# A change to a kernel

A Trainium2 kernel in Tile for eight cores. Each change is traced through the code before it is run; then its result is given, and at the end why.

## The inputs

From the reference program:

~~~python
kernel_name = 'mk_flamingo_gated_d2_seqx_r4_942aef'
~~~

The reference program's inputs, by name, type and shape, before any split over the cores:

~~~text
x: bfloat16 [64, 128, 256]
ctx_1024: bfloat16 [64, 128, 256]
g_xattn: bfloat16 [2]
g_ffn: bfloat16 [2]
L0_xattn_W_qkv: bfloat16 [256, 768]
L0_xattn_W_proj: bfloat16 [256, 256]
L0_xattn_b_proj: bfloat16 [256]
L0_ffn_router_w: bfloat16 [8, 256]
L0_ffn_w1: bfloat16 [8, 256, 1024]
L0_ffn_b1: bfloat16 [8, 1024]
L0_ffn_w2: bfloat16 [8, 1024, 256]
L0_ffn_b2: bfloat16 [8, 256]
L1_xattn_wq: bfloat16 [256, 256]
L1_xattn_wk: bfloat16 [256, 256]
L1_xattn_wv: bfloat16 [256, 256]
L1_xattn_wo: bfloat16 [256, 256]
L1_ffn_gate_W: bfloat16 [256, 4]
L1_ffn_gate_b: bfloat16 [4]
L1_ffn_W1: bfloat16 [4, 256, 256]
L1_ffn_b1: bfloat16 [4, 256]
L1_ffn_g1: bfloat16 [4, 256]
L1_ffn_be1: bfloat16 [4, 256]
L1_ffn_W2: bfloat16 [4, 256, 256]
L1_ffn_b2: bfloat16 [4, 256]
L1_ffn_g2: bfloat16 [4, 256]
L1_ffn_be2: bfloat16 [4, 256]
~~~

## The kernel

This version passes the check below.

~~~python
import numpy as np
from contextlib import ExitStack
from concourse import bass, mybir
BF = mybir.dt.bfloat16
HF = mybir.dt.float16
F32 = mybir.dt.float32
I32 = mybir.dt.int32
U32 = mybir.dt.uint32
ACT = mybir.ActivationFunctionType
OP = mybir.AluOpType
AX = mybir.AxisListType
ENG = mybir.EngineType
NB = 8
D = 256
H = 16
NE = 8
CAP = 1536.0
NX = 7
NT = NE + NX
NS = 5
FAST = True
def input_shard_spec():
    return {
        "x": (("core_a", "core_b", "hbm"), None, None),
        "ctx_1024": (("core_a", "core_b", "hbm"), None, None),
    }
def kernel(tc, ins, outs):
    nc = tc.nc
    out = outs[0][:, :, :]
    ins = {k: v[tuple(slice(None) for _ in v.shape)] for k, v in ins.items()}
    ctx = ExitStack()
    with ctx:
        _body(ctx, tc, nc, ins, out)
def _body(ctx, tc, nc, ins, out):
    V, S, G, T = nc.vector, nc.scalar, nc.gpsimd, nc.tensor
    cp = ctx.enter_context(tc.tile_pool(name="const", bufs=1))
    wk = ctx.enter_context(tc.tile_pool(name="work", bufs=2))
    w3 = ctx.enter_context(tc.tile_pool(name="work3", bufs=3))
    w1p = ctx.enter_context(tc.tile_pool(name="work1", bufs=1))
    sm = ctx.enter_context(tc.tile_pool(name="small", bufs=6))
    dr = ctx.enter_context(tc.tile_pool(name="dram", bufs=1, space=bass.MemoryType.DRAM))
    import ml_dtypes
    eye = np.eye(128, dtype=np.float32)
    cidb = nc.inline_tensor(eye.astype(ml_dtypes.bfloat16), name="c_identb")
    cidh = nc.inline_tensor(eye.astype(np.float16), name="c_identh")
    ctri = nc.inline_tensor(np.triu(np.ones((128, 128), np.float32), 1).astype(ml_dtypes.bfloat16), name="c_tri")
    clow = nc.inline_tensor(np.tril(np.ones((8, 8), np.float32), -1), name="c_low")
    ident = cp.tile([128, 128], BF, name="ident")
    identh = cp.tile([128, 128], HF, name="identh")
    tri = cp.tile([128, 128], BF, name="tri")
    cx = cp.tile([128, NB, D], BF, name="cx")
    xb = cp.tile([128, NB, D], BF, name="xb")
    wqkv = cp.tile([128, 2, 3 * D], BF, name="wqkv")
    cxr = ins["ctx_1024"].rearrange("b s d -> s b d")
    nc.sync.dma_start(out=ident[:], in_=cidb[:, :])
    nc.scalar.dma_start(out=xb[:], in_=ins["x"].rearrange("b s d -> s b d"))
    for i in range(2):
        nc.sync.dma_start(out=cx[:, 4 * i:4 * i + 4], in_=cxr[:, 4 * i:4 * i + 4])
    nc.sync.dma_start(out=wqkv[:], in_=ins["L0_xattn_W_qkv"].rearrange("(k p) n -> p k n", p=128))
    nc.scalar.dma_start(out=identh[:], in_=cidh[:, :])
    def load(shape, name, src, dt=BF, pool=cp):
        t = pool.tile(shape, dt, name=name)
        nc.sync.dma_start(out=t[:], in_=src)
        return t
    wp0 = load([128, 2, D], "wp0", ins["L0_xattn_W_proj"].rearrange("(k p) n -> p k n", p=128))
    gg = cp.tile([128, 4], BF, name="gg")
    nc.sync.dma_start(out=gg[:, 0:2], in_=ins["g_xattn"][None, :].to_broadcast([128, 2]))
    nc.sync.dma_start(out=gg[:, 2:4], in_=ins["g_ffn"][None, :].to_broadcast([128, 2]))
    def zrow(shape, name, rows_, src, pool=cp):
        t = pool.tile(shape, BF, name=name)
        V.memset(t[:], 0.0)
        nc.sync.dma_start(out=t[0:rows_, :], in_=src)
        return t
    brow = zrow([128, D], "brow", 1, ins["L0_xattn_b_proj"][None, :])
    rows = cp.tile([128, 128], BF, name="rows")
    V.memset(rows[:], 0.0)
    nc.sync.dma_start(out=rows[80:96, :], in_=ins["L0_ffn_router_w"].rearrange("e (m f) -> (e m) f", f=128))
    nc.sync.dma_start(out=rows[0:64, :], in_=ins["L0_ffn_b1"].rearrange("e (m f) -> (e m) f", f=128))
    nc.sync.dma_start(out=rows[64:72, :], in_=ins["L1_ffn_g1"].rearrange("e (m f) -> (e m) f", f=128))
    nc.sync.dma_start(out=rows[72:80, :], in_=ins["L1_ffn_be1"].rearrange("e (m f) -> (e m) f", f=128))
    nc.sync.dma_start(out=tri[:], in_=ctri[:, :])
    w4 = cp.tile([128, 4, 2, D], BF, name="w4")
    for i, n in enumerate(["wk", "wv", "wq", "wo"]):
        nc.sync.dma_start(out=w4[:, i], in_=ins["L1_xattn_" + n].rearrange("(k p) n -> p k n", p=128))
    pid = nc.sync.partition_id()
    lowm = cp.tile([128, 8], F32, name="lowm")
    nc.sync.dma_start(out=lowm[:], in_=clow[bass.ds(pid, 1), :].to_broadcast([128, 8]))
    ewx = ExitStack()
    ewp = ewx.enter_context(tc.tile_pool(name="expw", bufs=1))
    w1 = ewp.tile([128, NE, 2, 1024], BF, name="w1")
    w2 = ewp.tile([128, NE, 8, D], BF, name="w2")
    for e in range(NE):
        nc.sync.dma_start(out=w1[:, e], in_=ins["L0_ffn_w1"][e].rearrange("(k p) n -> p k n", p=128))
        nc.sync.dma_start(out=w2[:, e], in_=ins["L0_ffn_w2"][e].rearrange("(m p) n -> p m n", p=128))
    b2bc = load([128, NE * D], "b2bc", ins["L0_ffn_b2"].rearrange("(o e) f -> o (e f)", o=1).to_broadcast([128, NE * D]))
    gwt = load([128, 2, 4], "gwt", ins["L1_ffn_gate_W"].rearrange("(k p) n -> p k n", p=128))
    gbb = load([128, 4], "gbb", ins["L1_ffn_gate_b"][None, :].to_broadcast([128, 4]))
    xl_d = dr.tile([NB * 128, D], HF, name="xl_d")
    ys_d = dr.tile([NT * 128, D], HF, name="ys_d")
    ones = cp.tile([128, 128], BF, name="ones")
    V.memset(ones[:], 1.0)
    onesf = cp.tile([128, 1], F32, name="onesf")
    V.memset(onesf[:], 1.0)
    e0 = cp.tile([128, 128], HF, name="e0")
    V.memset(e0[:], 0.0)
    V.memset(e0[0:1, :], 1.0)
    nhalf = cp.tile([128, 8], F32, name="nhalf")
    V.memset(nhalf[:], -0.5)
    iot8 = cp.tile([128, 8], F32, name="iot8")
    G.iota(iot8[:], pattern=[[1, 8]], base=0, channel_multiplier=0, allow_small_or_imprecise_dtypes=True)
    iotl = cp.tile([128, 128], HF, name="iotl")
    G.iota(iotl[:], pattern=[[1, 128]], base=0, channel_multiplier=0, allow_small_or_imprecise_dtypes=True)
    iott = cp.tile([128, NT], F32, name="iott")
    G.iota(iott[:], pattern=[[1, NT]], base=0, channel_multiplier=0, allow_small_or_imprecise_dtypes=True)
    tokid = cp.tile([128, NB], F32, name="tokid")
    G.iota(tokid[:], pattern=[[128, NB]], base=0, channel_multiplier=1, allow_small_or_imprecise_dtypes=True)
    iotx = cp.tile([128, NX], F32, name="iotx")
    G.iota(iotx[:], pattern=[[1, NX]], base=0, channel_multiplier=0, allow_small_or_imprecise_dtypes=True)
    tg = cp.tile([128, 4], F32, name="tg")
    S.activation(tg[:], gg[:], ACT.Tanh)
    rTf = cp.tile([128, 128], F32, name="rTf")
    b1T, g1T, be1T = rTf[:, 0:64], rTf[:, 64:72], rTf[:, 72:80]
    rwT = cp.tile([128, 2, 8], BF, name="rwT")
    wpj = cp.tile([128, 2, 2, D], HF, name="wpj")
    brs = cp.tile([128, D], HF, name="brs")
    wq = cp.tile([128, 2, 2, 2, D], BF, name="wq")
    V.memset(wq[:, 0], 0.0)
    G.memset(wq[:, 1], 0.0)
    cxT = cp.tile([128, 2, NB * 128], HF, name="cxT")
    w4T = cp.tile([128, 4, 2, D], BF, name="w4T")
    kT = cp.tile([128, 2, 2, NB * 128], HF, name="kT")
    va = cp.tile([128, 2, NB, H, 17], HF, name="va")
    G.memset(va[:, :, :, :, 16:17], 1.0)
    X = cp.tile([128, NB, D], F32, name="X")
    Xs = [X]
    rds = cp.tile([128, 2, NB, H], F32, name="rds")
    xl = cp.tile([128, NB, D], HF, name="xl")
    L = cp.tile([128, NB, NE], F32, name="L")
    mx8 = cp.tile([128, NB, 8], F32, name="mx8")
    ix8 = cp.tile([128, NB, 8], U32, name="ix8")
    oh = cp.tile([128, NB, NE], BF, name="oh")
    ohs = cp.tile([128, NB + 1, NE], BF, name="ohs")
    V.memset(ohs[:, 0], 0.0)
    slf = cp.tile([128, NB], F32, name="slf")
    lof = cp.tile([128, NB], F32, name="lof")
    Am = cp.tile([128, NB, 128], HF, name="Am")
    def wq_prep(l, eng):
        for hf in range(2):
            for k in range(2):
                src = wqkv[:, k, 0:D] if l == 0 else w4T[:, 2, k]
                eng(wq[:, l, k, hf].rearrange("p (g c) -> p g c", c=32)[:, :, hf * 16:hf * 16 + 16],
                    src.rearrange("p (g c) -> p g c", c=32)[:, :, hf * 16:hf * 16 + 16])
    def k_prep(l, ps, g, c, eng):
        pk_ = ps.tile([128, 512], F32, name="pk", tag="kv")
        for k in range(2):
            lhs = wqkv[:, k, D + g * 128:D + (g + 1) * 128] if l == 0 else w4T[:, 0, k, g * 128:(g + 1) * 128]
            T.matmul(pk_[:], lhs, cxT[:, k, c * 512:(c + 1) * 512], start=(k == 0), stop=(k == 1))
        eng(kT[:, l, g, c * 512:(c + 1) * 512], pk_[:])
    def v_prep(l, ps, b, eng):
        pv = ps.tile([128, 2, D], F32, name="pv", tag="kv")
        for j in range(2):
            for k in range(2):
                rhs = wqkv[:, k, 2 * D:3 * D] if l == 0 else w4T[:, 1, k, :]
                T.matmul(pv[:, j], cxT[:, k, (b + j) * 128:(b + j + 1) * 128], rhs, start=(k == 0), stop=(k == 1))
        eng(va[:, l, b:b + 2, :, 0:16], pv[:].rearrange("p b (h d) -> p b h d", d=16))
    def tr2(ps, src, dst, eng):
        tp = ps.tile([128, 2, 128], HF, name="tp")
        for k in range(2):
            T.transpose(tp[:, k], src[:, k * 128:(k + 1) * 128], identh[:])
        eng(dst, tp[:])
    def rstd(rs, var):
        G.tensor_scalar_add(rs, var, 1e-5)
        G.tensor_tensor(rs, rs, nhalf[:, 0:rs.shape[-1]], OP.pow)
    def ln_stats(src_list, n):
        mv = sm.tile([128, n, 2], F32, name="mv%d" % n)
        for i, src in enumerate(src_list):
            st = sm.tile([128, 6], F32, name="st")
            V.bn_stats(st[:], src)
            V.bn_aggr(mv[:, i], st[:])
        rs = sm.tile([128, n], F32, name="rs%d" % n)
        rstd(rs[:], mv[:, :, 1])
        return mv, rs
    def a_xn(l, b, src, mv, rs):
        xn = wk.tile([128, D], HF, name="xn")
        V.tensor_scalar(xn[:], src, mv, rs, OP.subtract, OP.mult)
        return xn
    def a_xt(ps, xn):
        xnT = wk.tile([128, 2, 128], HF, name="xnT")
        tr2(ps, xn, xnT[:], V.tensor_copy)
        return xnT
    def a_q(l, ps, xnT):
        pq = ps.tile([128, 2, 2, 128], F32, name="pq")
        for hf in range(2):
            for g in range(2):
                for k in range(2):
                    T.matmul(pq[:, hf, g], wq[:, l, k, hf, g * 128:(g + 1) * 128], xnT[:, k], start=(k == 0), stop=(k == 1))
        qT = wk.tile([128, 2, 2, 128], HF, name="qT")
        S.copy(qT[:], pq[:])
        return qT
    def attn_q(l, ps, src, mv, rs):
        return a_q(l, ps, a_xt(ps, a_xn(l, 0, src, mv, rs)))
    def a_s(l, st_ps, b, qT, jp):
        bs = slice(b * 128, (b + 1) * 128)
        sps = st_ps.tile([128, 2, 2, 2, 128], F32, name="sps")
        for g in range(2):
            for jj in range(2):
                j = 2 * jp + jj
                r = slice(32 * j, 32 * j + 32)
                T.matmul(sps[:, jj, g], kT[r, l, g, bs], qT[r, :, g], start=True, stop=True)
        return sps
    def a_pv(ps, P, vb, rd):
        po = ps.tile([128, H, 17], F32, name="po")
        for j in range(4):
            for g in range(2):
                for hf in range(2):
                    h = g * 8 + j * 2 + hf
                    T.matmul(po[:, h], P[:, j, g, hf], vb[:, h], start=True, stop=True)
        V.reciprocal(rd, po[:, :, 16])
        on = wk.tile([128, H, 16], HF, name="on")
        V.tensor_tensor(on[:], po[:, :, 0:16], rd.unsqueeze(2).to_broadcast([128, H, 16]), OP.mult)
        return on
    def a_ot(ps, on):
        oT = wk.tile([128, 2, 128], HF, name="oT")
        tr2(ps, on[:].rearrange("p h d -> p (h d)"), oT[:], V.tensor_copy)
        return oT
    def a_py(l, ps, oT):
        py = ps.tile([128, D], F32, name="py")
        for k in range(2):
            T.matmul(py[:], oT[:, k], wpj[:, l, k], start=(k == 0), stop=(l == 1 and k == 1))
        if l == 0:
            T.matmul(py[:], e0[:], brs[:], start=False, stop=True)
        return py
    def attn_y(l, ps, on, src, dst):
        V.tensor_tensor(dst, a_py(l, ps, a_ot(ps, on))[:], src, OP.add)
    def attn_s_max(ps, st_ps, kb, qT):
        P = wk.tile([128, 4, 2, 2, 128], BF, name="P")
        for j in range(4):
            r = slice(32 * j, 32 * j + 32)
            sps = st_ps.tile([128, 2, 2, 128], F32, name="sps1")
            for g in range(2):
                for hf in range(2):
                    T.matmul(sps[:, g, hf], qT[r, hf, g], kb[r, g], start=True, stop=True)
            mx = sm.tile([128, 2, 2], F32, name="mx")
            V.tensor_reduce(mx[:], sps[:], AX.X, OP.max)
            sd = w1p.tile([128, 2, 2, 128], F32, name="sd")
            V.tensor_tensor(sd[:], sps[:], mx[:].unsqueeze(3).to_broadcast([128, 2, 2, 128]), OP.subtract)
            pr = w1p.tile([128, 2, 2, 128], BF, name="pr")
            S.activation(pr[:], sd[:], ACT.Exp, scale=0.25)
            for g in range(2):
                tp = ps.tile([128, 2, 128], BF, name="tpm")
                for hf in range(2):
                    T.transpose(tp[:, hf], pr[:, g, hf], ident[:])
                V.tensor_copy(P[:, j, g], tp[:])
        return P
    def attention_max(l, src):
        with ExitStack() as pp:
            ps = pp.enter_context(tc.tile_pool(name="psM%d" % l, bufs=1, space=bass.MemoryType.PSUM))
            st_ps = pp.enter_context(tc.tile_pool(name="psN%d" % l, bufs=2, space=bass.MemoryType.PSUM))
            flat = [t[:].rearrange("p b d -> p (b d)") for t in (src, Xs[l])]
            with tc.For_i(0, NB, 1) as b:
                xt = w1p.tile([128, D], F32, name="xt")
                kb = w1p.tile([128, 2, 128], HF, name="kb")
                vb = w1p.tile([128, H, 17], HF, name="vb")
                V.tensor_copy(xt[:], flat[0][:, bass.ds(b * 256, 256)])
                for g in range(2):
                    V.tensor_copy(kb[:, g], kT[:, l, g, bass.ds(b * 128, 128)])
                V.tensor_copy(vb[:].rearrange("p h d -> p (h d)"), va[:, l].rearrange("p b h d -> p (b h d)")[:, bass.ds(b * H * 17, H * 17)])
                mv, rs = ln_stats([xt[:]], 1)
                P = attn_s_max(ps, st_ps, kb, attn_q(l, ps, xt[:], mv[:, 0, 0:1], rs[:]))
                rd = sm.tile([128, H], F32, name="rd")
                yt = w1p.tile([128, D], F32, name="yt")
                attn_y(l, ps, a_pv(ps, P, vb, rd[:]), xt[:], yt[:])
                V.tensor_copy(flat[1][:, bass.ds(b * 256, 256)], yt[:])
    def unsafe_rows(l, ps):
        bad = cp.tile([128, NB * H], F32, name="bad%d" % l)
        nok = cp.tile([128, 1], F32, name="nok%d" % l)
        V.tensor_scalar(bad[:], rds[:, l].rearrange("p b h -> p (b h)"), 2.0 ** -100, None, OP.is_ge)
        V.scalar_tensor_tensor(bad[:], rds[:, l].rearrange("p b h -> p (b h)"), 2.0 ** 60, bad[:], OP.is_le, OP.mult, accum_out=nok[:])
        pn = ps.tile([1, 1], F32, name="pn", tag="py")
        T.matmul(pn[:], nok[:], onesf[:], start=True, stop=True)
        ni = cp.tile([1, 1], I32, name="ni%d" % l)
        V.tensor_scalar(ni[:], pn[:], -1.0, 128.0 * NB * H, OP.mult, OP.add)
        return ni
    def unsafe(ni):
        return nc.values_load(ni[0:1, 0:1], min_val=0, max_val=128 * NB * H) > 0
    pp = ExitStack()
    ps = pp.enter_context(tc.tile_pool(name="psA", bufs=2, space=bass.MemoryType.PSUM))
    for b in range(0, NB, 2):
        tp = ps.tile([128, 2, 256], BF, name="tpc")
        for j in range(2):
            for k in range(2):
                T.transpose(tp[:, k, j * 128:(j + 1) * 128], cx[:, b + j, k * 128:(k + 1) * 128], ident[:])
        (V.tensor_copy if b % 4 == 0 else S.copy)(cxT[:, :, b * 128:(b + 2) * 128], tp[:])
    wq_prep(0, V.tensor_copy)
    V.tensor_scalar_mul(wpj[:, 0], wp0[:], tg[:, 0:1])
    V.tensor_scalar_mul(brs[:], brow[:], tg[:, 0:1])
    mv0, rs0 = ln_stats([xb[:, b] for b in range(NB)], NB)
    for c in range(2):
        for g in range(2):
            k_prep(0, ps, g, c, V.tensor_copy if g == 0 else S.copy)
    for b in range(0, NB, 2):
        v_prep(0, ps, b, V.tensor_copy if b % 4 == 0 else S.copy)
    tp = ps.tile([128, 128], BF, name="tpr", tag="tpc")
    T.transpose(tp[:], rows[:], ident[:])
    V.tensor_copy(rTf[:], tp[:])
    V.tensor_copy(rwT[:], rTf[:, 80:96].rearrange("p (e m) -> p m e", m=2))
    pp.close()
    pp = ExitStack()
    ps = pp.enter_context(tc.tile_pool(name="psB", bufs=1, space=bass.MemoryType.PSUM, reuse_waits="tile"))
    st_ps = pp.enter_context(tc.tile_pool(name="psS", bufs=2, space=bass.MemoryType.PSUM, reuse_waits="tile"))
    class Router:
        def __init__(self):
            self.s, self.n, self.x, self.p = {}, {}, {}, {}
        def src(self, b):
            return X[:, b]
        def dst(self, b):
            return xl[:, b]
        def stat(self, b):
            self.s[b] = ln_stats([self.src(b)], 1)
        def nbias(self, b):
            mv, rs = self.s[b]
            self.n[b] = sm.tile([128, 1], F32, name="nb")
            V.scalar_tensor_tensor(self.n[b][:], mv[:, 0, 0:1], -1.0, rs[:], OP.mult, OP.mult)
        def norm(self, b):
            S.activation(self.dst(b), self.src(b), ACT.Identity, bias=self.n.pop(b)[:], scale=self.s.pop(b)[1][:])
            nc.sync.dma_start(out=xl_d[b * 128:(b + 1) * 128, :], in_=xl[:, b])
        def trans(self, b, ps):
            self.x[b] = wk.tile([128, 2, 128], HF, name="xlT")
            tr2(ps, xl[:, b], self.x[b][:], V.tensor_copy)
        def lin(self, b, ps):
            xlT = self.x.pop(b)
            pl = self.p[b] = ps.tile([128, NE], F32, name="pl", tag="py")
            for k in range(2):
                T.matmul(pl[:], xlT[:, k], rwT[:, k], start=(k == 0), stop=(k == 1))
            V.tensor_copy(L[:, b], pl[:])
        def arg(self, b):
            V.max(mx8[:, b], L[:, b])
            V.max_index(ix8[:, b], mx8[:, b], L[:, b])
            V.tensor_scalar(oh[:, b], iot8[:], ix8[:, b, 0:1], None, OP.is_equal)
        def pos(self, b, ps):
            pr = ps.tile([128, NE], F32, name="pr", tag="py")
            T.matmul(pr[:], tri[:], oh[:, b], start=True, stop=False)
            T.matmul(pr[:], ones[:], ohs[:, b], start=False, stop=True)
            V.tensor_tensor(ohs[:, b + 1], ohs[:, b], oh[:, b], OP.add)
            jk = sm.tile([128, NE], F32, name="jk")
            V.scalar_tensor_tensor(jk[:], pr[:], 1.0, oh[:, b], OP.mult, OP.mult, accum_out=slf[:, b:b + 1])
        def extra(self, b, ps):
            pass
        def all(self, ps):
            for b in range(NB):
                self.stat(b), self.nbias(b), self.norm(b), self.trans(b, ps), self.lin(b, ps), self.arg(b), self.pos(b, ps)
    def pipeline(l, srcs, prep, stats, R):
        xs_, xts, qs, s0, Ps, ons, ots, ms = {}, {}, {}, {}, {}, {}, {}, {}
        ok = lambda b: 0 <= b < NB
        flag = None
        def expo(b, jp, sps):
            if jp == 0:
                Ps[b] = wk.tile([128, 4, 2, 2, 128], BF, name="P")
            S.activation(Ps[b][:, 2 * jp:2 * jp + 2], sps[:], ACT.Exp, scale=0.25)
        with tc.manual_schedule(engines={ENG.PE, ENG.Activation, ENG.DVE}):
            for i in range(-4, NB + 4):
                if ok(i + 1):
                    expo(i + 1, 0, s0.pop(i + 1))
                    expo(i + 1, 1, a_s(l, st_ps, i + 1, qs.pop(i + 1), 1))
                if ok(i - 3):
                    R.pos(i - 3, ps)
                if ok(i - 1):
                    R.stat(i - 1)
                if ok(i + 2):
                    xts[i + 2] = a_xt(ps, xs_.pop(i + 2))
                if ok(i):
                    ons[i] = a_pv(ps, Ps.pop(i), va[:, l, i], rds[:, l, i])
                if ok(i - 1):
                    R.nbias(i - 1)
                if ok(i + 2):
                    qs[i + 2] = a_q(l, ps, xts.pop(i + 2))
                if ok(i - 2):
                    R.trans(i - 2, ps)
                if ok(i):
                    ots[i] = a_ot(ps, ons.pop(i))
                if ok(i - 1):
                    R.norm(i - 1)
                if ok(i - 2):
                    R.lin(i - 2, ps)
                if i == NB - 1:
                    flag = unsafe_rows(l, ps)
                R.extra(i, ps)
                if ok(i):
                    py = a_py(l, ps, ots.pop(i))
                if ok(i + 3):
                    xs_[i + 3] = a_xn(l, i + 3, srcs[:, i + 3], *ms.pop(i + 3))
                if ok(i):
                    V.tensor_tensor(Xs[l][:, i], py[:], srcs[:, i], OP.add)
                if ok(i + 2):
                    s0[i + 2] = a_s(l, st_ps, i + 2, qs[i + 2], 0)
                if ok(i - 2):
                    R.arg(i - 2)
                if ok(i + 4):
                    prep(i + 4)
                    ms[i + 4] = stats(i + 4)
        return flag
    router = Router()
    flag = pipeline(0, xb, lambda b: None, lambda b: (mv0[:, b, 0:1], rs0[:, b:b + 1]), router)
    pp.close()
    with tc.If(unsafe(flag), preferred_fallthrough_block=False):
        attention_max(0, xb)
        with tc.tile_pool(name="psR", bufs=2, space=bass.MemoryType.PSUM) as ps:
            router.all(ps)
    pp = ExitStack()
    ps = pp.enter_context(tc.tile_pool(name="psC", bufs=1, space=bass.MemoryType.PSUM, reuse_waits="tile"))
    lii = cp.tile([128, NB], I32, name="lii")
    V.tensor_copy(lii[:], slf[:])
    V.tensor_single_scalar(lii[:], lii[:], 127, op=OP.bitwise_and)
    V.tensor_copy(lof[:], lii[:])
    pc = ps.tile([128, NE], F32, name="pc")
    T.matmul(pc[:], ones[:], ohs[:, NB], start=True, stop=True)
    cnt = cp.tile([128, NE], F32, name="cnt")
    V.tensor_copy(cnt[:], pc[:])
    nt = cp.tile([128, NE], F32, name="nt")
    ti = cp.tile([128, NE], I32, name="ti")
    V.tensor_scalar(ti[:], cnt[:], 127.0, None, OP.add)
    V.tensor_single_scalar(ti[:], ti[:], 7, op=OP.arith_shift_right)
    V.tensor_scalar(nt[:], ti[:], -1.0, 0.0, OP.add, OP.max)
    ends = cp.tile([128, NE], F32, name="ends")
    z8 = cp.tile([128, NE], F32, name="z8")
    V.memset(z8[:], 0.0)
    V.tensor_tensor_scan(ends[:], nt[:], z8[:], 0.0, OP.add, OP.add)
    nx = cp.tile([128, 1], I32, name="nx")
    V.tensor_copy(nx[:], ends[:, NE - 1:NE])
    exf = cp.tile([128, NB], F32, name="exf")
    V.tensor_copy(exf[:], ix8[:, :, 0])
    xb2 = cp.tile([128, 2, NE], F32, name="xb2")
    V.tensor_tensor(xb2[:, 0], ends[:], nt[:], OP.subtract)
    sel = cp.tile([128, 2, NB, NE], F32, name="sel")
    sl2 = cp.tile([128, 2, NB], F32, name="sl2")
    V.tensor_tensor(sel[:, 0], oh[:], xb2[:, 0].unsqueeze(1).to_broadcast([128, NB, NE]), OP.mult)
    V.tensor_reduce(sl2[:, 0], sel[:, 0], AX.X, OP.add)
    q7 = cp.tile([128, NB], F32, name="q7")
    hi = cp.tile([128, NB], F32, name="hi")
    V.tensor_tensor(q7[:], slf[:], lof[:], OP.subtract)
    V.tensor_scalar(q7[:], q7[:], 1.0 / 128, None, OP.mult)
    V.tensor_tensor(hi[:], sl2[:, 0], exf[:], OP.subtract)
    V.scalar_tensor_tensor(hi[:], hi[:], NE - 1.0, q7[:], OP.add, OP.add)
    V.scalar_tensor_tensor(hi[:], q7[:], 1.0, hi[:], OP.is_ge, OP.mult)
    V.tensor_tensor(hi[:], hi[:], exf[:], OP.add)
    for b in range(NB):
        V.tensor_scalar(Am[:, b], iotl[:], lof[:, b:b + 1], None, OP.is_equal)
    Bm = cp.tile([128, NB, NT], HF, name="Bm")
    V.tensor_tensor(Bm[:], hi[:].unsqueeze(2).to_broadcast([128, NB, NT]), iott[:].unsqueeze(1).to_broadcast([128, NB, NT]), OP.is_equal)
    V.tensor_tensor(Bm[:], Bm[:], tokid[:].unsqueeze(2).to_broadcast([128, NB, NT]), OP.mult)
    pi = ps.tile([128, NT], F32, name="pi")
    for b in range(NB):
        T.matmul(pi[:], Am[:, b], Bm[:, b], start=(b == 0), stop=(b == NB - 1))
    srcix = cp.tile([128, NT], U32, name="srcix")
    V.tensor_copy(srcix[:], pi[:])
    cmp_ = cp.tile([128, NX, NE], F32, name="cmp")
    V.tensor_tensor(cmp_[:], ends[:].unsqueeze(1).to_broadcast([128, NX, NE]), iotx[:].unsqueeze(2).to_broadcast([128, NX, NE]), OP.is_le)
    ef = cp.tile([128, NX], F32, name="ef")
    V.tensor_reduce(ef[:], cmp_[:], AX.X, OP.add)
    ei = cp.tile([128, NX], I32, name="ei")
    V.tensor_scalar(ei[:], ef[:], 7.0, None, OP.min)
    every = cp.tile([128, 8, NE], F32, name="every")
    with tc.collective(replica_groups=[list(range(8))], shared_outs=[every[:]], sems=1) as cc:
        (recv,) = cc.sems
        inc = cc.remote_dma_broadcast_einops(every[:], cnt[:], remote_sem=recv, repeat="R p f -> S p R f")
        cc.wait_inc(recv, 16, acquire=[every[:]])
    gix = cp.tile([128, NB], U32, name="gix")
    prb = cp.tile([128, NB], F32, name="prb")
    def late_routing():
        V.scalar_tensor_tensor(gix[:], hi[:], 128.0, lof[:], OP.mult, OP.add)
        eo = cp.tile([128, NE, 8], F32, name="eo")
        V.tensor_tensor(eo[:], every[:].rearrange("p r e -> p e r"), lowm[:].unsqueeze(1).to_broadcast([128, NE, 8]), OP.mult)
        V.tensor_reduce(xb2[:, 1], eo[:], AX.X, OP.add)
        V.tensor_tensor(sel[:, 1], oh[:], xb2[:, 1].unsqueeze(1).to_broadcast([128, NB, NE]), OP.mult)
        V.tensor_reduce(sl2[:, 1], sel[:, 1], AX.X, OP.add)
        le = cp.tile([128, NB, NE], F32, name="le")
        V.tensor_tensor(le[:], L[:], mx8[:, :, 0:1].to_broadcast([128, NB, NE]), OP.subtract)
        S.activation(le[:], le[:], ACT.Exp)
        V.tensor_reduce(prb[:], le[:], AX.X, OP.add)
        V.reciprocal(prb[:], prb[:])
        V.tensor_scalar_mul(prb[:], prb[:], tg[:, 2:3])
        V.tensor_tensor(sl2[:, 1], sl2[:, 1], slf[:], OP.add)
        V.scalar_tensor_tensor(prb[:], sl2[:, 1], CAP, prb[:], OP.is_lt, OP.mult)
    pp.close()
    wm1, wm2 = [t[:].rearrange("p (k e) n -> p k e n", k=2) for t in (xb, cx)]
    for k in range(2):
        nc.sync.dma_start(out=wm1[:, k], in_=ins["L1_ffn_W1"][:, k * 128:(k + 1) * 128, :].rearrange("e p n -> p e n"))
        nc.sync.dma_start(out=wm2[:, k], in_=ins["L1_ffn_W2"][:, k * 128:(k + 1) * 128, :].rearrange("e p n -> p e n"))
    b12 = cp.tile([128, 2, D], BF, name="b12")
    b12c = cp.tile([128, 2, D], HF, name="b12c")
    V.memset(b12[:], 0.0)
    for k in range(2):
        nc.sync.dma_start(out=b12[0:4, k], in_=ins["L1_ffn_b%d" % (k + 1)])
    w1c = xl[:].rearrange("p (k e) n -> p k e n", k=2)
    w2c = cp.tile([128, 2, 4, D], HF, name="w2c")
    def centre(dst, src, n, name):
        sr = cp.tile([128, n], F32, name=name)
        V.tensor_reduce(sr[:], src, AX.X, OP.add)
        V.tensor_scalar(sr[:], sr[:], 1.0 / D, None, OP.mult)
        for i in range(n):
            V.tensor_scalar(dst[:, i], src[:, i], sr[:, i:i + 1], None, OP.subtract)
    def prep_experts(i):
        if i < 4:
            k = i % 2
            centre(*((w1c[:, k], wm1[:, k]) if i < 2 else (w2c[:, k], wm2[:, k])), 4, "sw%d" % i)
        elif i == 4:
            centre(b12c[:], b12[:], 2, "sb12")
    pp = ExitStack()
    ps = pp.enter_context(tc.tile_pool(name="psD", bufs=2, space=bass.MemoryType.PSUM, reuse_waits="tile"))
    w1e = w1[:].rearrange("p e k n -> p (e k n)")
    w2e = w2[:].rearrange("p e m n -> p (e m n)")
    ereg, xss, phs, hts = {}, {}, {}, {}
    def f_load(t):
        xs = w3.tile([128, D], HF, name="xs")
        G.indirect_dma_start(out=xs[:], out_offset=None, in_=xl_d[:, :],
                             in_offset=bass.IndirectOffsetOnAxis(ap=srcix[:, t:t + 1], axis=0))
        xss[t] = xs
    def f_up(t):
        e = ereg[t] = t if t < NE else nc.values_load(ei[0:1, t - NE:t - NE + 1], engines=[ENG.PE, ENG.DVE], min_val=0, max_val=NE - 1)
        xsT = wk.tile([128, 2, 128], HF, name="xsT")
        tr2(ps, xss.pop(t), xsT[:], V.tensor_copy)
        ph = ps.tile([128, 8, 128], F32, name="ph")
        for m in range(8):
            for k in range(2):
                T.matmul(ph[:, m], w1e[:, bass.ds(e * 2048 + (k * 1024 + m * 128), 128)], xsT[:, k], start=(k == 0), stop=(k == 1))
        phs[t] = ph
    def f_gelu(t):
        e = ereg[t]
        hb = wk.tile([128, 8, 128], HF, name="hb")
        V.tensor_tensor(hb[:], phs.pop(t)[:], b1T[:, bass.ds(e * 8, 8)].unsqueeze(2).to_broadcast([128, 8, 128]), OP.add)
        ht = wk.tile([128, 8, 128], HF, name="ht")
        S.activation(ht[:], hb[:], ACT.Gelu)
        hts[t] = ht
    def f_down(t):
        e = ereg.pop(t)
        ht = hts.pop(t)
        py = ps.tile([128, D], F32, name="py2")
        for m in range(8):
            T.matmul(py[:], ht[:, m], w2e[:, bass.ds(e * 2048 + m * 256, 256)], start=(m == 0), stop=(m == 7))
        ys = wk.tile([128, D], HF, name="ys")
        V.tensor_tensor(ys[:], py[:], b2bc[:, bass.ds(e * 256, 256)], OP.add)
        nc.sync.dma_start(out=ys_d[t * 128:(t + 1) * 128, :], in_=ys[:])
    stages = ((4, f_load), (2, f_up), (1, f_gelu), (0, f_down))
    def run(order, hook=None):
        n = len(order)
        for i in range(-4, n):
            if hook and i == 3:
                hook()
            for d, f in stages:
                if 0 <= i + d < n:
                    f(order[i + d])
    with tc.If(nc.values_load(nx[0:1, 0:1], min_val=0, max_val=NX) > NS, preferred_fallthrough_block=False):
        run(list(range(NE + NS, NT)))
    run(list(range(NE + NS)), late_routing)
    for i in range(5):
        prep_experts(i)
    pp.close()
    yg = cp.tile([128, NB, D], HF, name="yg")
    for b in range(NB):
        G.indirect_dma_start(out=yg[:, b], out_offset=None, in_=ys_d[:, :],
                             in_offset=bass.IndirectOffsetOnAxis(ap=gix[:, b:b + 1], axis=0))
    pp = ExitStack()
    ps = pp.enter_context(tc.tile_pool(name="psK", bufs=3, space=bass.MemoryType.PSUM, reuse_waits="tile"))
    for i in range(4):
        tp = ps.tile([128, 2, 256], BF, name="tpw", tag="kv")
        for k in range(2):
            for j in range(2):
                T.transpose(tp[:, k, j * 128:(j + 1) * 128], w4[:, i, j, k * 128:(k + 1) * 128], ident[:])
        (V.tensor_copy if i % 2 else S.copy)(w4T[:, i], tp[:])
    V.tensor_scalar_mul(wpj[:, 1], w4T[:, 3], tg[:, 1:2])
    wq_prep(1, S.copy)
    for c in range(2):
        for g in range(2):
            k_prep(1, ps, g, c, V.tensor_copy if g else S.copy)
    for b in range(0, NB, 2):
        v_prep(1, ps, b, V.tensor_copy if b % 4 else S.copy)
    pp.close()
    ewx.close()
    gat = ctx.enter_context(tc.tile_pool(name="gat", bufs=1))
    X1 = gat.tile([128, NB, D], F32, name="X1")
    Xs.append(X1)
    g2bc = load([128, 4 * D], "g2bc", ins["L1_ffn_g2"].rearrange("(o e) f -> o (e f)", o=1).to_broadcast([128, 4 * D]), pool=gat)
    be2x = gat.tile([128, NB, D], BF, name="be2x")
    V.memset(be2x[:], 0.0)
    for b in range(NB):
        nc.sync.dma_start(out=be2x[4 * b:4 * b + 4, b], in_=ins["L1_ffn_be2"])
    pp = ExitStack()
    ps = pp.enter_context(tc.tile_pool(name="psE", bufs=1, space=bass.MemoryType.PSUM, reuse_waits="tile"))
    st_ps = pp.enter_context(tc.tile_pool(name="psF", bufs=2, space=bass.MemoryType.PSUM, reuse_waits="tile"))
    def add_experts(b):
        V.scalar_tensor_tensor(X[:, b], yg[:, b], prb[:, b:b + 1], X[:, b], OP.mult, OP.add)
    def stats1(b):
        mv, rs = ln_stats([X[:, b]], 1)
        return mv[:, 0, 0:1], rs[:]
    c2 = gat.tile([128, 4, D], HF, name="c2")
    V.memset(c2[:], 0.0)
    be1h = gat.tile([128, 8], HF, name="be1h")
    nbe1 = gat.tile([128, 8], F32, name="nbe1")
    V.tensor_copy(be1h[:], be1T)
    V.tensor_scalar(nbe1[:], be1T, -1.0, None, OP.mult)
    sel = gat.tile([128, 4, 256], HF, name="sel")
    V.tensor_copy(sel[:], identh[:, 0:4].unsqueeze(2).to_broadcast([128, 4, 256]))
    x3s = gat.tile([128, NB, D], HF, name="x3s")
    x3T = gat.tile([128, NB // 2, 2, 256], HF, name="x3T")
    gp8 = gat.tile([128, NB, 8], F32, name="gp8")
    G.memset(gp8[:], -1e30)
    m8s = gat.tile([128, NB, 8], F32, name="m8s")
    i8s = gat.tile([128, NB, 8], U32, name="i8s")
    class Gate(Router):
        def src(self, b):
            return X1[:, b]
        def norm(self, b):
            S.activation(x3s[:, b], X1[:, b], ACT.Identity, bias=self.n.pop(b)[:], scale=self.s.pop(b)[1][:])
        def trans(self, b, ps):
            self.x[b] = x3T[:, b // 2, :, (b % 2) * 128:(b % 2) * 128 + 128]
            tr2(ps, x3s[:, b], self.x[b], V.tensor_copy)
        def lin(self, b, ps):
            xt = self.x.pop(b)
            pg = ps.tile([128, 4], F32, name="pg", tag="py")
            for k in range(2):
                T.matmul(pg[:], xt[:, k], gwt[:, k], start=(k == 0), stop=(k == 1))
            V.tensor_tensor(gp8[:, b, 0:4], pg[:], gbb[:], OP.add)
        def arg(self, b):
            V.max(m8s[:, b], gp8[:, b])
            V.max_index(i8s[:, b], m8s[:, b], gp8[:, b])
        def pos(self, b, ps):
            pass
        def extra(self, b, ps):
            if 0 <= b < 4:
                pc2 = ps.tile([1, D], F32, name="pc2", tag="py")
                for k in range(2):
                    T.matmul(pc2[:], be1h[:, b * 2 + k:b * 2 + k + 1], w2c[:, k, b], start=(k == 0), stop=False)
                T.matmul(pc2[:], identh[:, b:b + 1], b12c[:, 1], start=False, stop=True)
                S.copy(c2[0:1, b], pc2[:])
    gate = Gate()
    flag = pipeline(1, X, add_experts, stats1, gate)
    pp.close()
    with tc.If(unsafe(flag), preferred_fallthrough_block=False):
        attention_max(1, X)
        with tc.tile_pool(name="psT", bufs=2, space=bass.MemoryType.PSUM) as ps:
            gate.all(ps)
    wts = gat.tile([128, NB, 4], F32, name="wts")
    wpad = gat.tile([128, 128], HF, name="wpad")
    wT = gat.tile([128, 128], HF, name="wT")
    G.memset(wpad[:], 0.0)
    def gates(ps):
        ex = gat.tile([128, 2, NB], F32, name="ex")
        i2 = gat.tile([128, NB, 2], F32, name="i2")
        V.tensor_copy(i2[:], i8s[:, :, 0:2])
        V.tensor_tensor(ex[:, 0], m8s[:, :, 1], m8s[:, :, 0], OP.subtract)
        S.activation(ex[:, 0], ex[:, 0], ACT.Exp)
        V.tensor_scalar(ex[:, 1], ex[:, 0], 1.0, None, OP.add)
        V.reciprocal(ex[:, 1], ex[:, 1])
        V.tensor_scalar(ex[:, 1], ex[:, 1], tg[:, 3:4], None, OP.mult)
        V.tensor_tensor(ex[:, 0], ex[:, 0], ex[:, 1], OP.mult)
        wt2 = gat.tile([128, NB, 4], F32, name="wt2")
        for t, c in ((wts, 0), (wt2, 1)):
            V.tensor_tensor(t[:], iot8[:, 0:4].unsqueeze(1).to_broadcast([128, NB, 4]), i2[:, :, c:c + 1].to_broadcast([128, NB, 4]), OP.is_equal)
            V.tensor_tensor(t[:], t[:], ex[:, 1 - c].unsqueeze(2).to_broadcast([128, NB, 4]), OP.mult)
        V.tensor_tensor(wts[:], wts[:], wt2[:], OP.add)
        V.tensor_copy(wpad[:, 0:32], wts[:].rearrange("p b e -> p (b e)"))
        wTp = ps.tile([128, 128], HF, name="wTp", tag="v")
        T.transpose(wTp[:], wpad[:], identh[:])
        V.tensor_copy(wT[:], wTp[:])
    evp = ctx.enter_context(tc.tile_pool(name="evp", bufs=1))
    pp = ExitStack()
    psh = pp.enter_context(tc.tile_pool(name="psG", bufs=3, space=bass.MemoryType.PSUM, reuse_waits="tile"))
    ps1 = pp.enter_context(tc.tile_pool(name="psV", bufs=1, space=bass.MemoryType.PSUM, reuse_waits="tile"))
    ps2 = pp.enter_context(tc.tile_pool(name="psH", bufs=2, space=bass.MemoryType.PSUM, reuse_waits="tile"))
    NP = NB // 2
    NU = NP * 4
    hs, sqs, vs, sds, nbs, us, ts, p2s, v2s, accs = ({} for _ in range(10))
    def s_up(u):
        p, e = divmod(u, 4)
        h = psh.tile([128, 2, 256], F32, name="h")
        for m in range(2):
            for k in range(2):
                T.matmul(h[:, m], w1c[:, k, e, m * 128:(m + 1) * 128], x3T[:, p, k], start=(k == 0), stop=False)
            T.matmul(h[:, m], b12c[:, 0, m * 128:(m + 1) * 128], sel[:, e], start=False, stop=True)
        hs[u] = h
    def s_sq(u):
        sq = w3.tile([128, 2, 256], BF, name="sq")
        S.activation(sq[:], hs[u][:], ACT.Square)
        sqs[u] = sq
    def s_var(u):
        sq = sqs.pop(u)
        v = ps1.tile([128, 260], F32, name="v")
        for m in range(2):
            T.matmul(v[:, 0:256], inv[:], sq[:, m], start=(m == 0), stop=(m == 1))
        for i in range(2):
            for m in range(2):
                T.matmul(v[:, 256 + i:257 + i], sq[:, m, i * 128:(i + 1) * 128], inv[:, 0:1], start=(m == 0), stop=(m == 1))
        vs[u] = v
    def s_sd(u):
        v = vs.pop(u)
        sd = w4p.tile([128, 256], HF, name="sd1")
        S.activation(sd[:], v[:, 0:256], ACT.Sqrt, bias=eps[:])
        t = sm.tile([128, 2], F32, name="t")
        V.tensor_scalar(t[:], v[:, 256:258], 1e-5, 1e-10, OP.mult, OP.add)
        sds[u], ts[u] = sd, t
    def s_nb(u):
        e = u % 4
        nb = w3.tile([128, 2, 256], HF, name="nbx")
        for m in range(2):
            (G if m else V).tensor_scalar(nb[:, m], sds[u][:], nbe1[:, e * 2 + m:e * 2 + m + 1], None, OP.mult)
        nbs[u] = nb
    def s_relu(u):
        e = u % 4
        h, nb = hs.pop(u), nbs.pop(u)
        ut = w3.tile([128, 2, 256], HF, name="ut")
        for m in range(2):
            V.scalar_tensor_tensor(ut[:, m], h[:, m], g1T[:, e * 2 + m:e * 2 + m + 1], nb[:, m], OP.mult, OP.max)
        us[u] = ut
    def s_down(u):
        e = u % 4
        ut, sd = us.pop(u), sds.pop(u)
        p2 = ps2.tile([128, 2, D], F32, name="p2")
        for i in range(2):
            c = slice(i * 128, (i + 1) * 128)
            for k in range(2):
                T.matmul(p2[:, i], ut[:, k, c], w2c[:, k, e], start=(k == 0), stop=False)
            T.matmul(p2[:, i], sd[:, c], c2[:, e], start=False, stop=True)
        p2s[u] = p2
    def s_var2(u):
        v2 = sm.tile([128, 2], F32, name="v2")
        for i in range(2):
            jk = wk.tile([128, D], BF, name="jk2")
            S.activation(jk[:], p2s[u][:, i], ACT.Square, scale=1.0 / 16, accum_out=v2[:, i:i + 1])
        G.tensor_tensor(v2[:], v2[:], ts.pop(u)[:], OP.add)
        S.activation(v2[:], v2[:], ACT.Sqrt)
        v2s[u] = v2
    def s_out(u):
        p, e = divmod(u, 4)
        p2 = p2s.pop(u)
        sc = v2s.pop(u)
        V.reciprocal(sc[:], sc[:])
        V.tensor_tensor(sc[:], sc[:], wts[:, 2 * p:2 * p + 2, e], OP.mult)
        zz = wk.tile([128, 2, D], HF, name="zz")
        for i in range(2):
            V.scalar_tensor_tensor(zz[:, i], p2[:, i], sc[:, i:i + 1], g2bc[:, e * 256:(e + 1) * 256], OP.mult, OP.mult)
        us[u] = zz
    def s_acc(u):
        p, e = divmod(u, 4)
        if e == 0:
            accs[p] = ps2.tile([128, 2, D], F32, name="acc")
            T.matmul(accs[p][:], dtg[:], x3s[:, 2 * p:2 * p + 2], start=True, stop=False)
            for i in range(2):
                T.matmul(accs[p][:, i], wT[:], be2x[:, 2 * p + i], start=False, stop=False)
        T.matmul(accs[p][:], identh[:], us.pop(u)[:], start=False, stop=(e == 3))
    w4p = ctx.enter_context(tc.tile_pool(name="work4", bufs=4))
    dtg = gat.tile([128, 128], HF, name="dtg")
    V.tensor_scalar_mul(dtg[:], identh[:], tg[:, 3:4])
    inv = gat.tile([128, 128], BF, name="inv")
    V.memset(inv[:], 1.0 / D)
    eps = gat.tile([128, 1], F32, name="eps")
    V.memset(eps[:], 1e-5)
    o3 = out.rearrange("(r b) s d -> s r b d", r=8)
    evs = [evp.tile([128, 8, 2, D], BF, name="ev%d" % p) for p in range(NP)]
    with tc.collective(replica_groups=[list(range(8))], shared_outs=[t[:] for t in evs], sems=NP) as cc:
        sems = cc.sems
        def fetch(p):
            cc.wait_inc(sems[p], 16, acquire=[evs[p][:]])
            for r in range(8):
                (nc.sync if r % 2 else nc.scalar).dma_start(out=o3[:, r, 2 * p:2 * p + 2], in_=evs[p][:, r])
        def g_out(p):
            fin = w3.tile([128, 2, D], BF, name="fin")
            V.tensor_tensor(fin[:], accs.pop(p)[:], X1[:, 2 * p:2 * p + 2], OP.add)
            cc.remote_dma_broadcast_einops(evs[p][:], fin[:], remote_sem=sems[p], repeat="R p b f -> S p R b f")
            if p > 0:
                fetch(p - 1)
        gates(ps1)
        order = ((1, s_down), (0, s_out), (4, s_up), (4, s_sq), (3, s_var), (2, s_relu), (3, s_sd), (3, s_nb), (1, s_var2), (0, s_acc))
        for i in range(-4, NU):
            for d, f in order:
                if 0 <= i + d < NU:
                    f(i + d)
            if i >= 0 and i % 4 == 3:
                g_out(i // 4)
        fetch(NP - 1)
    pp.close()
~~~

## The check

Each version is built for the chip and then run in the instruction-level simulator with its race detector on. The run must end, and the outputs must be finite and agree with the reference within bounds. A version can fail by a data race, a semaphore race, a deadlock, NaN or inf, wrong values, a read of memory that it has not written, or a refusal by the build. The simulator fills memory that was never written with NaN and refuses most reads of bytes that still belong to an earlier tile. Tile gives a tile its slot at its first write; tiles of one tag take their slots in the order in which the code first writes them, while other ready work may be reordered; a deadlock over slots is found when the kernel is built.

## Change 1, to the kernel above

~~~diff
--- before.py
+++ after.py
@@ -208,13 +208,15 @@
                 r = slice(32 * j, 32 * j + 32)
                 T.matmul(sps[:, jj, g], kT[r, l, g, bs], qT[r, :, g], start=True, stop=True)
         return sps
-    def a_pv(ps, P, vb, rd):
+    def a_pv(ps, P, vb):
         po = ps.tile([128, H, 17], F32, name="po")
         for j in range(4):
             for g in range(2):
                 for hf in range(2):
                     h = g * 8 + j * 2 + hf
                     T.matmul(po[:, h], P[:, j, g, hf], vb[:, h], start=True, stop=True)
+        return po
+    def a_on(po, rd):
         V.reciprocal(rd, po[:, :, 16])
         on = wk.tile([128, H, 16], HF, name="on")
         V.tensor_tensor(on[:], po[:, :, 0:16], rd.unsqueeze(2).to_broadcast([128, H, 16]), OP.mult)
@@ -223,15 +225,17 @@
         oT = wk.tile([128, 2, 128], HF, name="oT")
         tr2(ps, on[:].rearrange("p h d -> p (h d)"), oT[:], V.tensor_copy)
         return oT
-    def a_py(l, ps, oT):
-        py = ps.tile([128, D], F32, name="py")
+    def a_py(l, py, oT):
         for k in range(2):
-            T.matmul(py[:], oT[:, k], wpj[:, l, k], start=(k == 0), stop=(l == 1 and k == 1))
+            T.matmul(py, oT[:, k], wpj[:, l, k], start=(k == 0), stop=(l == 1 and k == 1))
         if l == 0:
-            T.matmul(py[:], e0[:], brs[:], start=False, stop=True)
-        return py
+            T.matmul(py, e0[:], brs[:], start=False, stop=True)
+    def p_tile(ps):
+        return ps.tile([128, 272], F32, name="py")
     def attn_y(l, ps, on, src, dst):
-        V.tensor_tensor(dst, a_py(l, ps, a_ot(ps, on))[:], src, OP.add)
+        py = p_tile(ps)
+        a_py(l, py[:, 0:256], a_ot(ps, on))
+        V.tensor_tensor(dst, py[:, 0:256], src, OP.add)
     def attn_s_max(ps, st_ps, kb, qT):
         P = wk.tile([128, 4, 2, 2, 128], BF, name="P")
         for j in range(4):
@@ -269,17 +273,17 @@
                 P = attn_s_max(ps, st_ps, kb, attn_q(l, ps, xt[:], mv[:, 0, 0:1], rs[:]))
                 rd = sm.tile([128, H], F32, name="rd")
                 yt = w1p.tile([128, D], F32, name="yt")
-                attn_y(l, ps, a_pv(ps, P, vb, rd[:]), xt[:], yt[:])
+                attn_y(l, ps, a_on(a_pv(ps, P, vb), rd[:]), xt[:], yt[:])
                 V.tensor_copy(flat[1][:, bass.ds(b * 256, 256)], yt[:])
     def unsafe_rows(l, ps):
         bad = cp.tile([128, NB * H], F32, name="bad%d" % l)
         nok = cp.tile([128, 1], F32, name="nok%d" % l)
         V.tensor_scalar(bad[:], rds[:, l].rearrange("p b h -> p (b h)"), 2.0 ** -100, None, OP.is_ge)
         V.scalar_tensor_tensor(bad[:], rds[:, l].rearrange("p b h -> p (b h)"), 2.0 ** 60, bad[:], OP.is_le, OP.mult, accum_out=nok[:])
-        pn = ps.tile([1, 1], F32, name="pn", tag="py")
-        T.matmul(pn[:], nok[:], onesf[:], start=True, stop=True)
+        pn = p_tile(ps)
+        T.matmul(pn[0:1, 0:1], nok[:], onesf[:], start=True, stop=True)
         ni = cp.tile([1, 1], I32, name="ni%d" % l)
-        V.tensor_scalar(ni[:], pn[:], -1.0, 128.0 * NB * H, OP.mult, OP.add)
+        V.tensor_scalar(ni[:], pn[0:1, 0:1], -1.0, 128.0 * NB * H, OP.mult, OP.add)
         return ni
     def unsafe(ni):
         return nc.values_load(ni[0:1, 0:1], min_val=0, max_val=128 * NB * H) > 0
@@ -327,28 +331,36 @@
         def trans(self, b, ps):
             self.x[b] = wk.tile([128, 2, 128], HF, name="xlT")
             tr2(ps, xl[:, b], self.x[b][:], V.tensor_copy)
-        def lin(self, b, ps):
+        def lin(self, b, py):
             xlT = self.x.pop(b)
-            pl = self.p[b] = ps.tile([128, NE], F32, name="pl", tag="py")
             for k in range(2):
-                T.matmul(pl[:], xlT[:, k], rwT[:, k], start=(k == 0), stop=(k == 1))
-            V.tensor_copy(L[:, b], pl[:])
-        def arg(self, b):
-            V.max(mx8[:, b], L[:, b])
-            V.max_index(ix8[:, b], mx8[:, b], L[:, b])
-            V.tensor_scalar(oh[:, b], iot8[:], ix8[:, b, 0:1], None, OP.is_equal)
-        def pos(self, b, ps):
-            pr = ps.tile([128, NE], F32, name="pr", tag="py")
-            T.matmul(pr[:], tri[:], oh[:, b], start=True, stop=False)
-            T.matmul(pr[:], ones[:], ohs[:, b], start=False, stop=True)
+                T.matmul(py[:, 256:264], xlT[:, k], rwT[:, k], start=(k == 0), stop=(k == 1))
+            V.tensor_copy(L[:, b], py[:, 256:264])
+        def arg(self, b, k):
+            if k == 0:
+                V.max(mx8[:, b], L[:, b])
+            elif k == 1:
+                V.max_index(ix8[:, b], mx8[:, b], L[:, b])
+            else:
+                V.tensor_scalar(oh[:, b], iot8[:], ix8[:, b, 0:1], None, OP.is_equal)
+        def pos(self, b, py):
+            pr = py[:, 264:272]
+            T.matmul(pr, tri[:], oh[:, b], start=True, stop=False)
+            T.matmul(pr, ones[:], ohs[:, b], start=False, stop=True)
             V.tensor_tensor(ohs[:, b + 1], ohs[:, b], oh[:, b], OP.add)
             jk = sm.tile([128, NE], F32, name="jk")
-            V.scalar_tensor_tensor(jk[:], pr[:], 1.0, oh[:, b], OP.mult, OP.mult, accum_out=slf[:, b:b + 1])
+            V.scalar_tensor_tensor(jk[:], pr, 1.0, oh[:, b], OP.mult, OP.mult, accum_out=slf[:, b:b + 1])
         def extra(self, b, ps):
             pass
         def all(self, ps):
             for b in range(NB):
-                self.stat(b), self.nbias(b), self.norm(b), self.trans(b, ps), self.lin(b, ps), self.arg(b), self.pos(b, ps)
+                py = p_tile(ps)
+                self.stat(b), self.nbias(b), self.norm(b), self.trans(b, ps), self.lin(b, py)
+                for k in range(3):
+                    self.arg(b, k)
+                self.pos(b, py)
+    def keep_warm(py):
+        T.matmul(py[:, 0:256], ident[:], cxT[:, 0, 0:256], start=True, stop=True)
     def pipeline(l, srcs, prep, stats, R):
         xs_, xts, qs, s0, Ps, ons, ots, ms = {}, {}, {}, {}, {}, {}, {}, {}
         ok = lambda b: 0 <= b < NB
@@ -359,42 +371,54 @@
             S.activation(Ps[b][:, 2 * jp:2 * jp + 2], sps[:], ACT.Exp, scale=0.25)
         with tc.manual_schedule(engines={ENG.PE, ENG.Activation, ENG.DVE}):
             for i in range(-4, NB + 4):
+                py = p_tile(ps)
                 if ok(i + 1):
-                    expo(i + 1, 0, s0.pop(i + 1))
-                    expo(i + 1, 1, a_s(l, st_ps, i + 1, qs.pop(i + 1), 1))
-                if ok(i - 3):
-                    R.pos(i - 3, ps)
+                    for jp in range(2):
+                        expo(i + 1, jp, s0.pop((i + 1, jp)))
+                if ok(i + 2):
+                    xts[i + 2] = a_xt(ps, xs_.pop(i + 2))
+                if ok(i):
+                    po = a_pv(ps, Ps.pop(i), va[:, l, i])
                 if ok(i - 1):
                     R.stat(i - 1)
                 if ok(i + 2):
-                    xts[i + 2] = a_xt(ps, xs_.pop(i + 2))
+                    qs[i + 2] = a_q(l, ps, xts.pop(i + 2))
                 if ok(i):
-                    ons[i] = a_pv(ps, Ps.pop(i), va[:, l, i], rds[:, l, i])
+                    ons[i] = a_on(po, rds[:, l, i])
+                if ok(i - 2):
+                    R.trans(i - 2, ps)
+                if -2 <= i < NB:
+                    keep_warm(py)
+                if ok(i):
+                    ots[i] = a_ot(ps, ons.pop(i))
+                if ok(i - 2):
+                    R.lin(i - 2, py)
                 if ok(i - 1):
                     R.nbias(i - 1)
-                if ok(i + 2):
-                    qs[i + 2] = a_q(l, ps, xts.pop(i + 2))
-                if ok(i - 2):
-                    R.trans(i - 2, ps)
-                if ok(i):
-                    ots[i] = a_ot(ps, ons.pop(i))
-                if ok(i - 1):
                     R.norm(i - 1)
                 if ok(i - 2):
-                    R.lin(i - 2, ps)
+                    R.arg(i - 2, 0)
+                if ok(i - 3):
+                    R.pos(i - 3, py)
                 if i == NB - 1:
                     flag = unsafe_rows(l, ps)
                 R.extra(i, ps)
+                if -2 <= i < NB:
+                    keep_warm(py)
                 if ok(i):
-                    py = a_py(l, ps, ots.pop(i))
+                    a_py(l, py[:, 0:256], ots.pop(i))
                 if ok(i + 3):
                     xs_[i + 3] = a_xn(l, i + 3, srcs[:, i + 3], *ms.pop(i + 3))
+                if ok(i - 2):
+                    R.arg(i - 2, 1)
                 if ok(i):
-                    V.tensor_tensor(Xs[l][:, i], py[:], srcs[:, i], OP.add)
+                    V.tensor_tensor(Xs[l][:, i], py[:, 0:256], srcs[:, i], OP.add)
                 if ok(i + 2):
-                    s0[i + 2] = a_s(l, st_ps, i + 2, qs[i + 2], 0)
+                    qT = qs.pop(i + 2)
+                    for jp in range(2):
+                        s0[i + 2, jp] = a_s(l, st_ps, i + 2, qT, jp)
                 if ok(i - 2):
-                    R.arg(i - 2)
+                    R.arg(i - 2, 2)
                 if ok(i + 4):
                     prep(i + 4)
                     ms[i + 4] = stats(i + 4)
@@ -614,20 +638,21 @@
         def trans(self, b, ps):
             self.x[b] = x3T[:, b // 2, :, (b % 2) * 128:(b % 2) * 128 + 128]
             tr2(ps, x3s[:, b], self.x[b], V.tensor_copy)
-        def lin(self, b, ps):
+        def lin(self, b, py):
             xt = self.x.pop(b)
-            pg = ps.tile([128, 4], F32, name="pg", tag="py")
             for k in range(2):
-                T.matmul(pg[:], xt[:, k], gwt[:, k], start=(k == 0), stop=(k == 1))
-            V.tensor_tensor(gp8[:, b, 0:4], pg[:], gbb[:], OP.add)
-        def arg(self, b):
-            V.max(m8s[:, b], gp8[:, b])
-            V.max_index(i8s[:, b], m8s[:, b], gp8[:, b])
+                T.matmul(py[:, 256:260], xt[:, k], gwt[:, k], start=(k == 0), stop=(k == 1))
+            V.tensor_tensor(gp8[:, b, 0:4], py[:, 256:260], gbb[:], OP.add)
+        def arg(self, b, k):
+            if k == 0:
+                V.max(m8s[:, b], gp8[:, b])
+            elif k == 1:
+                V.max_index(i8s[:, b], m8s[:, b], gp8[:, b])
         def pos(self, b, ps):
             pass
         def extra(self, b, ps):
             if 0 <= b < 4:
-                pc2 = ps.tile([1, D], F32, name="pc2", tag="py")
+                pc2 = ps.tile([1, D], F32, name="pc2", tag="tp")
                 for k in range(2):
                     T.matmul(pc2[:], be1h[:, b * 2 + k:b * 2 + k + 1], w2c[:, k, b], start=(k == 0), stop=False)
                 T.matmul(pc2[:], identh[:, b:b + 1], b12c[:, 1], start=False, stop=True)
~~~

### Trace

1. Hunks in order.
 - `a_pv` is split: it returns `po`, and `a_on(po, rd)` does the reciprocal and the multiply. Tag `po` stays.
 - `a_py` now takes an access pattern `py`. `p_tile(ps)` makes a [128, 272] F32 tile named `py`, and `attn_y` uses it.
 - `attention_max` calls `a_on(a_pv(...))`.
 - `unsafe_rows`: `pn` was a [1, 1] tile with `tag="py"`. It is now `p_tile(ps)`, used at `pn[0:1, 0:1]`.
 - Router: `lin` writes `py[:, 256:264]`, `pos` writes `py[:, 264:272]`, and `arg` is cut into three parts by `k`. `all` makes one `py` per block.
 - `keep_warm(py)` is a new matmul into `py[:, 0:256]`.
 - `pipeline`: `py = p_tile(ps)` stands at the head of every trip. Both `sps` tiles are computed one trip earlier, and many calls are reordered.
 - Gate: `lin` and `arg` get the same treatment, and `pc2` moves from tag `py` to tag `tp`.

2. PSUM space of the pipeline. `psB` has `bufs=1` with tags `tp` (512 bytes, one bank), `pq` (2 KiB, one bank), `po` (16·17·4 = 1088 bytes, one bank) and `py` (272·4 = 1088 bytes, one bank). That is 4 banks. `psS` has `bufs=2` with `sps` at 2·2·2·128·4 = 4 KiB, two banks each, so 4 banks. The total is 8 of 8, so space holds, and `py` has exactly one slot. The whole of one `py` tile lies inside one bank.

3. Does sharing one bank among three column ranges spoil accumulation? The Trainium skill's PSUM page states that a `first_mm` matmul clears the written-bits, not the data, over the whole bank in the quadrants it writes. Trip i=5 on PE: `keep_warm` (0:256, closed), `lin(3)` with k=0,1 (256:264), `pos(2)` with two matmuls (264:272), `keep_warm`, then `a_py` with three matmuls (0:256). Each group ends before the next `start=True`, and no group is resumed, so cleared bits cost nothing. Data of 256:272 survives until DVE reads it. The DVE reads in `lin` and `pos` are in the same tensor and bank as the PE writes, and Tile serialises same-bank pairs of two engines within a tensor, so no collision follows.

4. Is `keep_warm` legal? `ident` is BF [128, 128] and the moving operand is `cxT[:, 0, 0:256]`, HF, 256 columns. Both are 2-byte types in SBUF and the output is fp32 within one bank. `cxT` is written in the psA phase before either pipeline, and `ident` by the first DMA. Its result is overwritten by `a_py`'s `start=True` for trips 0 to 7, and nobody reads it in trips -2 and -1. Values are unaffected.

5. The `sps` rotation. At i=-1, `a_s` for block 1 writes two `sps` tiles after its `qT` is made. At i=0 the head runs `expo(1, 0)` and `expo(1, 1)`, which read both. The next two `a_s` calls come at the tail of i=0 and take the slots those reads free. First use: i=-2 makes block 0, and i=-1 consumes it. Last: i=5 makes block 7, and i=6 consumes it. Every wait points backward in the order of PE and ACT. No cycle comes from this tag.

6. The `arg` split. Block b runs `arg(b, 0)`, `arg(b, 1)` and `arg(b, 2)` at trip b+2, all after `lin(b)` wrote `L[:, b]`. `pos(b)` comes at trip b+3 and reads `oh[:, b]`, written the trip before. `ohs[:, b]` is written by `pos(b-1)` one trip earlier, and `ohs[:, 0]` by the memset. Each is written before it is read.

7. Now the life of the `py` slot across trips. At i=3 `py` is first written by `keep_warm` and last read by `V.tensor_tensor(Xs[l][:, i], py[:, 0:256], ...)`. The i=4 tile is first written by the i=4 `keep_warm`, which lies after that DVE add in program order, so the slot frees. At i=8 to 10 only `lin` and `pos` write it (`lin` to i=9), and at i=11 nothing does. At i=-4 and -3 nothing is written and no slot is taken. Ordinary trips close.

8. Trip i=7 differs: does `unsafe_rows` fit inside the life of `py`? The order there on PE is:
 - `keep_warm(py)`, the first write, which takes the single `py` slot;
 - `R.lin(5, py)` and `R.pos(4, py)`;
 - `if i == NB - 1: flag = unsafe_rows(l, ps)`, which runs `pn = p_tile(ps)` and `T.matmul(pn[0:1, 0:1], nok[:], onesf[:], ...)`;
 - `keep_warm(py)` again;
 - `a_py(l, py[:, 0:256], ots.pop(i))`, and then on DVE the add that reads `py[:, 0:256]`.

 `pn` is a second tile of the same name `py` in the same pool, and the name serves as the tag: the old code put `pl`, `pr` and `pn` with `tag="py"` beside a tile only named `py`. Its first write needs the one slot. That slot is released when all accessors of the trip's `py` are done, and these include the second `keep_warm`, `a_py` and the DVE add, all after the `pn` matmul.

9. Could reordering escape it? The loop stands under `tc.manual_schedule(engines={ENG.PE, ENG.Activation, ENG.DVE})`, which names PE and DVE, so the printed order is the one meant for those engines. The `pn` matmul stands before `a_py` on PE and waits for a release that `a_py` must precede. Even with free order, tiles of a tag take slots in first-write order, so `py` holds it first; and letting `a_py` overtake `pn` is what the manual schedule excludes. Formerly `pn` was fully used before that trip's `py` was first written, so the slot passed on. The cycle now exists in `pipeline(0, ...)`.

10. Remaining places. In Gate, `extra` takes tag `tp` for `pc2`: 1 KiB, one bank, written, read by `S.copy`, and finished before the next `tr2`; the preceding `tp` from `a_ot` and from `R.trans` has already been read by its copy. In `Router.all` the pools have `bufs=2`, and each block's `py` is used up in turn. In `attn_y` the `py` is first written after `a_ot`, with no second `py` inside its life. `a_on` runs after `a_q`, and `po` is reread only there. `pn[0:1, 0:1]` is written before it is read.

11. Weighing. The one fault found is the nested `py` allocation at trip 7 with one slot. It depends on no timing: PE would wait for a slot whose release depends on PE's own later matmuls. Such a slot cycle is found at build time, ahead of any numeric result. The forecast is a deadlock over the `py` slot.

Verdict before the run: it deadlocks (chance of passing: 4 in 100).

### Result

The version deadlocked.

~~~text
concourse.bass_interp.DeadlockException: Deadlock detected!
Tile py_1012 (needed by I-1013, InstMatmult from kernel.py::284) is waiting for a slot of tag 'py' (without tag= or offset=, a tile's tag is its name) of pool 'psB' (bufs=1); all of that tag's slots are held by py_956.
If the tiles on a line above must be live at the same time, raise bufs= for their tag or give some of them another tag.
Core 0, ins I-1015, InstTensorScalarPtr from kernel.py::286 deadlocked waiting for instruction I-1013, InstMatmult from kernel.py::284 to complete in instruction I-1015
Core 0, ins I-1016, InstMatmult from kernel.py::363 deadlocked waiting for instruction I-1013, InstMatmult from kernel.py::284 to start in instruction I-1016
Core 0, ins I-1017, InstMatmult from kernel.py::230 deadlocked waiting for instruction I-1016, InstMatmult from kernel.py::363 to start in instruction I-1017
Core 0, ins I-1018, InstMatmult from kernel.py::230 deadlocked waiting for instruction I-1017, InstMatmult from kernel.py::230 to start in instruction I-1018
Core 0, ins I-1019, InstMatmult from kernel.py::232 deadlocked waiting for instruction I-1018, InstMatmult from kernel.py::230 to start in instruction I-1019
Core 0, ins I-1020, InstMaxIndex from kernel.py::343 deadlocked waiting for instruction I-1015, InstTensorScalarPtr from kernel.py::286 to start in instruction I-1020
Core 0, ins I-1021, InstTensorTensor from kernel.py::415 deadlocked waiting for instruction I-1019, InstMatmult from kernel.py::232 to complete in instruction I-1021
Core 0, ins I-1021, InstTensorTensor from kernel.py::415 deadlocked waiting for instruction I-1020, InstMaxIndex from kernel.py::343 to start in instruction I-1021
Core 0, ins I-1022, InstTensorScalarPtr from kernel.py::345 deadlocked waiting for instruction I-1020, InstMaxIndex from kernel.py::343 to complete in instruction I-1022
Core 0, ins I-1022, InstTensorScalarPtr from kernel.py::345 deadlocked waiting for
~~~

## Trying a fix

Steps 8 and 9 found it: py_1012 is `pn`, I-1013 its matmul (line 284), and py_956 is trip 7's `py` in `psB`, held for I-1016 to I-1019 and I-1021. The message is cut. `pn` needs no own slot: reuse `py` while columns 0:256 hold nothing needed.

~~~diff
--- before.py
+++ after.py
@@ -276,10 +276,10 @@
                 attn_y(l, ps, a_on(a_pv(ps, P, vb), rd[:]), xt[:], yt[:])
                 V.tensor_copy(flat[1][:, bass.ds(b * 256, 256)], yt[:])
-    def unsafe_rows(l, ps):
+    def unsafe_rows(l, py):
         bad = cp.tile([128, NB * H], F32, name="bad%d" % l)
         nok = cp.tile([128, 1], F32, name="nok%d" % l)
         V.tensor_scalar(bad[:], rds[:, l].rearrange("p b h -> p (b h)"), 2.0 ** -100, None, OP.is_ge)
         V.scalar_tensor_tensor(bad[:], rds[:, l].rearrange("p b h -> p (b h)"), 2.0 ** 60, bad[:], OP.is_le, OP.mult, accum_out=nok[:])
-        pn = p_tile(ps)
+        pn = py
         T.matmul(pn[0:1, 0:1], nok[:], onesf[:], start=True, stop=True)
         ni = cp.tile([1, 1], I32, name="ni%d" % l)
@@ -402,5 +402,5 @@
                     R.pos(i - 3, py)
                 if i == NB - 1:
-                    flag = unsafe_rows(l, ps)
+                    flag = unsafe_rows(l, py)
                 R.extra(i, ps)
                 if -2 <= i < NB:
~~~

No second `py` is requested in either pipeline, so the slot cycle is gone. The count lands in column 0 between two closed groups. DVE reads it before the second `keep_warm` overwrites it, and Tile orders that within one tile. PSUM stays at 8 banks. `pc2` on tag `tp` follows the copies of both earlier transposes. The remaining risk is a fault in the later phases that the deadlock hid, notably in the reordered second pipeline. Chance of passing: 88 in 100.

The patched version passed the check.

The run confirms that without a second `py` tile the build finds no slot cycle and the outputs agree with the reference; the patched version was not run on a chip. The patch cures the fault and gives up no part of the change. In trip 7 the second `keep_warm` waits for the read of the count, as the old slot handover made `a_py` wait. The printed code shows no other place to mend, and no run tested the `pc2` move alone.

## Why change 1 failed

The rule, from the message and the code: a tile without `tag=` or `offset=` is tagged by its name, and two tiles of a one-slot tag cannot be live together. In the passing kernel `pn` used the same tag, but `py` was allocated and written inside `a_py`, after `unsafe_rows` had read `pn`. That order protected these lines. It is gone because the trip's `py` is now first written before `unsafe_rows`, by `keep_warm`, and is still needed after it, by `a_py` and the add; a `p_tile` call at the head of the trip takes no slot by itself.

On a chip. The build stops while the instructions are being ordered, so no program exists and nothing reaches a chip.

The trace in hindsight. Step 8 decided it, with step 9 closing the escape by reordering; both hold. Step 1 is loose where it says that both `sps` tiles are computed one trip earlier: the tile for `jp` 0 was already made in the trip before its use, and only the one for `jp` 1 has moved. The result settles that the nested allocation is refused under the manual schedule. The other placements cleared in steps 2 to 7 and 10 stand in the patched version too, which passed, with `pn` now the trip's own `py`. Step 9's statement that the printed order binds PE is borne out by the second `keep_warm` waiting for the `pn` matmul to start.

To carry over. When the first write of a tile moves earlier or its last use moves later, list every other tile of its tag, or of its name where no `tag=` or `offset=` is given, that is first written or still in use between those two points. Count the tiles that are live together against `bufs`, including those in trips guarded by a condition such as `i == NB - 1`.
